# A change to a kernel

A Trainium2 kernel in Tile. Each change is traced through the code before it is run; then its result is given, and at the end why.

## The inputs

From the reference program:

~~~python
kernel_name = 'mk_cond_seq_d1_seqx_r2_beb6f3'
def setup_inputs(seed: int=0):
    np.random.seed(seed)
    _w = jnp.asarray
    def _rec_inputs():
        import jax
        import jax.numpy as jnp
        _rk = jax.random.key(seed)
        x = 1.648e-05 + 1 * jax.random.normal(jax.random.fold_in(_rk, 1), (2, 2048, 576), jnp.float32)
        _lenS = 2048 - jax.random.randint(jax.random.fold_in(_rk, 7), (2,), 0, max(1, 2048 // 4) + 1, jnp.int32)
        _lenS2 = 2048 - jax.random.randint(jax.random.fold_in(_rk, 8), (2,), 0, max(1, 2048 // 4) + 1, jnp.int32)
        cond_1152 = 0.00914911 + 1.00357 * jax.random.normal(jax.random.fold_in(_rk, 11), (2, 576), jnp.float32)
        return (x, cond_1152)
    x, cond_1152 = _rec_inputs()
    def _L0_cond_setup():
        import jax, jax.numpy as jnp
        import numpy as np
        HID = 576
        HEADS = 16
        HD = HID // HEADS
        MLP = int(HID * 4.0)
        def _ln(x, eps, gamma=None, beta=None):
            mu = jnp.mean(x, axis=-1, keepdims=True)
            var = jnp.mean(jnp.square(x - mu), axis=-1, keepdims=True)
            y = (x - mu) / jnp.sqrt(var + eps)
            if gamma is not None:
                y = y * gamma + beta
            return y
        key = jax.random.key(seed)
        ks = jax.random.split(key, 12)
        B, N, C = (8, 512, HID)
        s = lambda k, *sh: jax.random.normal(k, sh, dtype=jnp.float32) * 0.02
        return {'x': jax.random.normal(ks[0], (B, N, C), dtype=jnp.float32), 'c': jax.random.normal(ks[1], (B, C), dtype=jnp.float32), 'w_qkv': s(ks[2], C, 3 * C), 'b_qkv': jnp.zeros((3 * C,), jnp.float32), 'w_proj': s(ks[3], C, C), 'b_proj': jnp.zeros((C,), jnp.float32), 'qn_g': jnp.ones((HD,), jnp.float32), 'qn_b': jnp.zeros((HD,), jnp.float32), 'kn_g': jnp.ones((HD,), jnp.float32), 'kn_b': jnp.zeros((HD,), jnp.float32), 'w1': s(ks[4], C, MLP), 'b1': jnp.zeros((MLP,), jnp.float32), 'w2': s(ks[5], MLP, C), 'b2': jnp.zeros((C,), jnp.float32), 'w_ada': s(ks[6], C, 6 * C), 'b_ada': jnp.zeros((6 * C,), jnp.float32)}
    _L0_cond_all = _L0_cond_setup()
    _L0_cond_in = {k: v for k, v in _L0_cond_all.items() if k in ('w_qkv', 'b_qkv', 'w_proj', 'b_proj', 'qn_g', 'qn_b', 'kn_g', 'kn_b', 'w1', 'b1', 'w2', 'b2', 'w_ada', 'b_ada')}
    del _L0_cond_all
    return {'x': x, 'cond_1152': cond_1152, 'L0_cond_w_qkv': _L0_cond_in['w_qkv'], 'L0_cond_b_qkv': _L0_cond_in['b_qkv'], 'L0_cond_w_proj': _L0_cond_in['w_proj'], 'L0_cond_b_proj': _L0_cond_in['b_proj'], 'L0_cond_qn_g': _L0_cond_in['qn_g'], 'L0_cond_qn_b': _L0_cond_in['qn_b'], 'L0_cond_kn_g': _L0_cond_in['kn_g'], 'L0_cond_kn_b': _L0_cond_in['kn_b'], 'L0_cond_w1': _L0_cond_in['w1'], 'L0_cond_b1': _L0_cond_in['b1'], 'L0_cond_w2': _L0_cond_in['w2'], 'L0_cond_b2': _L0_cond_in['b2'], 'L0_cond_w_ada': _L0_cond_in['w_ada'], 'L0_cond_b_ada': _L0_cond_in['b_ada']}
~~~

## The kernel

This version passes the check below. Parts that the changes do not touch are left out, as marked.

~~~python
from contextlib import ExitStack, contextmanager
import concourse.bass as bass
import concourse.tile as tile
from concourse import mybir
from concourse.masks import make_identity
from concourse._compat import with_exitstack
F32 = mybir.dt.float32
I32 = mybir.dt.int32
AF = mybir.ActivationFunctionType
ALU = mybir.AluOpType
AX = mybir.AxisListType
PSUM = bass.MemoryType.PSUM
P = 128
BOUND = 32.0
FULL = 4
NKC = FULL + 1
# ... lines 17 to 38 left out
):
    nc = tc.nc
    B, N, C = x.shape
    MLP = w1.shape[1]
    HD = qn_g.shape[0]
    H = C // HD
    NT = N // P
    NPAIR = H // 2
    HALF = C // 2
    BLK = 512
    NBLK = N // BLK
    TPB = BLK // P
    NF = MLP // P
# ... lines 52 to 54 left out
    const = ctx.enter_context(tc.tile_pool(name="const", bufs=1))
    dram = ctx.enter_context(tc.tile_pool(name="dram", bufs=1, space=bass.MemoryType.DRAM))
    psum = {}
    @contextmanager
    def psum_pools():
        with (
            tc.tile_pool(name="ps_s", bufs=3, space=PSUM) as psum["s"],
            tc.tile_pool(name="ps_a", bufs=1, space=PSUM) as psum["a"],
        ):
            yield
    def s_tile():
        return psum["s"].tile([P, 2, 512], F32, tag="s", name="s")
    def acc_tile():
        return psum["a"].tile([P, 2, 512], F32, tag="acc", name="acc")
    def opened(name, bufs=1, side="left"):
        stack = ExitStack()
        pool = stack.enter_context(tc.tile_pool(name=name, bufs=bufs, side=side, reuse_waits="tile"))
        return pool, stack.close
    def opened_psum(**bufs):
        stack = ExitStack()
        for n, count in bufs.items():
            psum[n] = stack.enter_context(
                tc.tile_pool(name=f"ps_{n}", bufs=count, space=PSUM, reuse_waits="tile")
            )
        return stack.close
# ... lines 80 to 85 left out
    ident = const.tile([P, P], F32, name="ident")
# ... lines 87 to 94 left out
    with tc.tile_pool(name="bound", bufs=1, side="right") as bound:
# ... lines 96 to 109 left out
    mod = const.tile([P, 4, NKC, B], F32, name="mod")
# ... lines 111 to 130 left out
        ps = s_tile()[:, 0, :PART]
# ... lines 132 to 156 left out
    def feature_rows(pool, was, bb):
        ps = ada_rows(was)
        rows = pool.tile([P, 384], F32, name="rows", bufs=1)
# ... lines 160 to 181 left out
        ps = ada_rows(was)
# ... lines 183 to 205 left out
    with psum_pools(), tc.tile_pool(name="ada", bufs=2) as ada:
# ... lines 207 to 240 left out
    b1_sb = const.tile([P, NF], F32, name="b1_sb")
# ... lines 242 to 258 left out
        ps = s_tile()
# ... lines 260 to 264 left out
    def modulated(dst, src, which, b):
        t4, t1 = transposed(*src)
        for k in range(NKC):
            nc.scalar.activation(
                dst[:, k, :],
                t4[:, k * P : (k + 1) * P] if k < FULL else t1[:, :P],
                AF.Identity,
                bias=mod[:, which, k, b : b + 1],
                scale=mod[:, which + 1, k, b : b + 1],
            )
    def whole(outs, stationary, moving, first):
        for a in range(2):
            for k in range(FULL):
                nc.tensor.matmul(
                    outs[a],
                    stationary(k, a),
                    moving(k, a),
                    start=(first and k == 0),
                    stop=(not first and k == FULL - 1),
                )
    def halved(outs, stationary, moving, first):
        for a in range(2):
            r = slice(64 * a, 64 * a + 64)
            nc.tensor.matmul(
                outs[a], stationary(FULL, a)[r], moving(FULL, a)[r], start=first, stop=not first
            )
    def two_products(outs, stationary, moving, turn):
        parts = (whole, halved) if turn % 2 == 0 else (halved, whole)
        for part in parts:
            part(outs, stationary, moving, part is parts[0])
    def attention_inputs(b, qk, vt, vv):
        with tc.tile_pool(name=f"a1_{b}", bufs=1) as a1, tc.tile_pool(name=f"a2_{b}", bufs=3) as a2:
# ... lines 297 to 303 left out
            def normed(t):
                xt = a2.tile([P, C], F32, name="xt")
                nc.sync.dma_start(out=xt, in_=x[b, t * P : (t + 1) * P, :])
                xnt = a2.tile([P, NKC, P], F32, name="xnt")
                modulated(xnt, row_norm(a2, xt), 0, b)
                return xnt
            def products(t, xnt):
                for w in range(3):
# ... lines 312 to 318 left out
                    bias = halves(bq[:, w * C : (w + 1) * C])
# ... lines 320 to 329 left out
            def head_norm(t):
                both = qk[:, :, t, :].rearrange("p w (h d) -> p w h d", d=HD)
                sums = a2.tile([P, 2, H], F32, name="sums")
# ... lines 333 to 347 left out
            xnt = normed(0)
            for t in range(NT):
                ahead = normed(t + 1) if t + 1 < NT else None
                products(t, xnt)
                head_norm(t)
                xnt = ahead
    def attention(b, qk, vt):
        with tc.tile_pool(name=f"b1_{b}", bufs=1) as b1p, tc.tile_pool(name=f"b2_{b}", bufs=2) as b2p:
# ... lines 356 to 363 left out
            def by_feature(n, p, blk, dst, g):
                st = stage[n, blk % 2]
                src = qk[:, 1 if n == "k" else 0, blk * TPB : (blk + 1) * TPB, p * 2 * HD : (p + 1) * 2 * HD]
# ... lines 367 to 385 left out
            def largest(p, step):
                t, kq = divmod(step, NBLK)
                blk, i = divmod(t, TPB)
                if i == 0 and kq == 0:
                    maxima[p, blk] = b2p.tile([P, TPB, 2, NBLK], F32, name="mx", bufs=6)
# ... lines 391 to 401 left out
            def shifted_q(p, qb):
# ... lines 403 to 406 left out
                qt = b2p.tile([P, BLK], F32, name="qs")
                by_feature("m", p, qb, qt, "q")
                return qt
            def scores(p, qt, kc):
                ps = s_tile()
                for h in range(2):
                    r = slice(64 * h, 64 * h + 64)
# ... lines 414 to 416 left out
                pt = b2p.tile([P, 2, BLK], F32, name="pt", bufs=3)
                nc.scalar.activation(pt, ps, AF.Exp, scale=SCALE)
# ... lines 419 to 429 left out
            def finish(p, qb, acc):
                ot = b2p.tile([P, BLK], F32, name="ot")
                nc.scalar.copy(ot, acc)
                tp = s_tile()[:, 0, :]
                for i in range(TPB):
                    nc.tensor.transpose(tp[:, i * P : (i + 1) * P], ot[:, i * P : (i + 1) * P], ident)
                o4 = tp.rearrange("p (t h e) -> p t h e", t=TPB, h=2)
                inv = b2p.tile([P, TPB, 2], F32, name="inv")
                nc.vector.reciprocal(inv, o4[:, :, :, HD])
                dst = qk[:, 0, qb * TPB : (qb + 1) * TPB, p * 2 * HD : (p + 1) * 2 * HD]
                nc.vector.tensor_tensor(
                    dst.rearrange("p t (h d) -> p t h d", d=HD),
                    o4[:, :, :, 0:HD],
                    inv.unsqueeze(3).to_broadcast([P, TPB, 2, HD]),
                    ALU.mult,
                )
            steps = NBLK * NT
            for i in range(2 * NBLK):
# ... lines 448 to 450 left out
            for i in range(2 * NBLK):
                prepare(1, i)
            for p in range(NPAIR):
                behind = None
                for s in range(steps):
                    qb, kc = divmod(s, NT)
# ... lines 457 to 468 left out
                    if p + 2 < NPAIR and qb == NBLK - 1 and kc % 2 == 1:
                        prepare(p + 2, kc // 2)
                values(p, *behind)
                finish(p, NBLK - 1, behind[0])
    def projection(b, qk):
        with tc.tile_pool(name=f"c1_{b}", bufs=1) as c1, tc.tile_pool(name=f"c2_{b}", bufs=3) as c2:
            wp = c1.tile([P, NKC, C], F32, name="wp")
            load_rows(wp, w_proj)
            g1, gb1 = gate_rows(c1, 0, b), gate_rows(c1, 1, b)
            def by_feature(t):
                ott = c2.tile([P, NKC, P], F32, name="ott")
                tail = c2.tile([P, 2, 64], F32, name="tail")
                nc.gpsimd.tensor_copy(
                    tail, qk[:, 0, t, 512:576].unsqueeze(1).to_broadcast([P, 2, 64])
                )
                t4, t1 = transposed(qk[:, 0, t, 0:512], tail.rearrange("p a e -> p (a e)"))
                nc.scalar.copy(ott[:, 0:4, :].rearrange("p k n -> p (k n)"), t4)
                nc.scalar.copy(ott[:, 4, :], t1[:, :P])
                return ott
            ott = by_feature(0)
            for t in range(NT):
                xt = c2.tile([P, C], F32, name="xt")
                nc.sync.dma_start(out=xt, in_=x[b, t * P : (t + 1) * P, :])
                nc.gpsimd.tensor_tensor(xt, xt, gb1, ALU.add)
                ahead = by_feature(t + 1) if t + 1 < NT else None
                ps = s_tile()
                two_products(
                    [ps[:, a, :HALF] for a in range(2)],
                    lambda k, a: ott[:, k, :],
                    lambda k, a: wp[:, k, a * HALF : (a + 1) * HALF],
# ... lines 499 to 502 left out
                nc.vector.tensor_tensor(x1, x1, xt, ALU.add)
                nc.gpsimd.dma_start(out=x1_dram[b, t * P : (t + 1) * P, :], in_=x1)
                ott = ahead
    def block_of_any():
        gains_by_partition()
        with tc.tile_pool(name="ada_later", bufs=2) as ada:
# ... lines 509 to 511 left out
        with tc.tile_pool(name="qkv", bufs=1) as qkvp:
            for b in range(B):
# ... lines 514 to 519 left out
        with tc.tile_pool(name="m1", bufs=1) as m1, tc.tile_pool(name="m2", bufs=2) as m2:
            w1_sb = m1.tile([P, NKC, MLP], F32, name="w1_sb")
            for c in range(4):
                f = slice(c * C, (c + 1) * C)
                load_rows(w1_sb[:, :, f], w1[:, f])
            w2_sb = m1.tile([P, NF, C], F32, name="w2_sb")
            for c in range(3):
                f = slice(c * NF // 3, (c + 1) * NF // 3)
# ... lines 528 to 531 left out
            ht = m1.tile([P, NF, BLK], F32, name="ht")
            g2 = [gate_rows(m1, 2, b) for b in range(B)]
            gb2 = [gate_rows(m1, 3, b) for b in range(B)]
            def block_inputs(n):
                b, blk = divmod(n, NBLK)
                x1 = m2.tile([P, TPB, C], F32, name="x1")
                nc.sync.dma_start(
                    out=x1,
                    in_=x1_dram[b, blk * BLK : (blk + 1) * BLK, :].rearrange("(t p) c -> p t c", p=P),
                )
                xnt = m2.tile([P, NKC, BLK], F32, name="xnt")
                for i in range(TPB):
                    xn = row_norm(m2, x1[:, i, :])
                    modulated(xnt[:, :, i * P : (i + 1) * P], xn, 2, b)
                    nc.gpsimd.tensor_tensor(x1[:, i, :], x1[:, i, :], gb2[b], ALU.add)
                return x1, xnt
            nxt = block_inputs(0)
            for n in range(B * NBLK):
                b, blk = divmod(n, NBLK)
                x1, xnt = nxt
                for f2 in range(NF // 2):
                    ps = s_tile()
                    two_products(
                        [ps[:, j, :] for j in range(2)],
                        lambda k, j: w1_sb[:, k, (2 * f2 + j) * P : (2 * f2 + j + 1) * P],
                        lambda k, j: xnt[:, k, :],
                        f2,
                    )
                    for j in range(2):
                        f = 2 * f2 + j
                        nc.scalar.activation(ht[:, f, :], ps[:, j, :], AF.Gelu, bias=b1_sb[:, f : f + 1])
                if n + 1 < B * NBLK:
                    nxt = block_inputs(n + 1)
                for i in range(TPB):
                    ps = s_tile()
                    for a in range(2):
                        for f in range(NF):
                            nc.tensor.matmul(
                                ps[:, a, :HALF],
                                ht[:, f, i * P : (i + 1) * P],
                                w2_sb[:, f, a * HALF : (a + 1) * HALF],
                                start=(f == 0),
                                stop=(f == NF - 1),
                            )
                    y = m2.tile([P, C], F32, name="y")
                    nc.vector.tensor_tensor(halves(y), ps[:, :, :HALF], halves(g2[b]), ALU.mult)
                    nc.vector.tensor_tensor(y, y, x1[:, i, :], ALU.add)
                    t0 = blk * BLK + i * P
                    nc.gpsimd.dma_start(out=out[b, t0 : t0 + P, :], in_=y)
    def head_rows(first):
        at = first
        while at < first + HD:
            n = min(P - at % P, first + HD - at)
            yield at // P, at % P, at - first, n
            at += n
    def block_of_small():
        xs = {}
        def token_tiles(count):
            pool, close = opened("xs", side="right")
            more = [pool.tile([P, C + 64], F32, name=f"xt{i}") for i in range(count - 1)]
            xs.update(pool=pool, tiles=[*more, x_first])
            return close
        close_xs = token_tiles(5)
        outs, close_outs = opened("outs", side="right")
        qo = outs.tile([P, NKC, N], F32, name="qo")
        kv, close_kv = opened("kv")
        kr = kv.tile([P, NQK - NKC, N], F32, name="kr")
        vt = kv.tile([P, NT * H * HV + 64 - HV], F32, name="vt")
        vv = vt[:, 0 : NT * H * HV].rearrange("p (t h e) -> p t h e", t=NT, h=H)
        kts = [kv.tile([P, N], F32, name=f"kt{i}") for i in range(2)]
        qts = [kv.tile([P, BLK], F32, name=f"qt{i}") for i in range(3)]
# ... lines 603 to 606 left out
        den_dram = dram.tile([B, NPAIR, NBLK, 2, BLK], F32, name="den_dram")
        def chunk(c, cols):
            return qo[:, c, cols] if c < NKC else kr[:, c - NKC, cols]
        def take_heads(dst, first, cols):
            for h in range(2):
                for c, row, d, n in head_rows(first + h * HD):
                    nc.sync.dma_start(
                        out=dst[64 * h + d : 64 * h + d + n, :], in_=chunk(c, cols)[row : row + n, :]
                    )
        def take_k(p, blk=None):
            cols = slice(0, N) if blk is None else slice(blk * BLK, (blk + 1) * BLK)
            take_heads(kts[p % 2][:, cols], C + p * 2 * HD, cols)
        def take_q(p, qb):
            cols = slice(qb * BLK, (qb + 1) * BLK)
            take_heads(qts[(p * NBLK + qb) % 3], p * 2 * HD, cols)
        def last_chunk(dst, w, groups, f):
            src = w[512:576, :].rearrange("p (g a f) -> p g a f", g=groups, a=2)
            for a in range(2):
                nc.sync.dma_start(out=dst[64 * a : 64 * a + 64, :, :], in_=src[:, :, a, :])
        def input_weights():
            pool, close = opened("wq")
            wq = pool.tile([P, FULL, 3 * C], F32, name="wq")
            wq4 = pool.tile([P, 3, HALF], F32, name="wq4")
            bq = pool.tile([P, 3 * C], F32, name="bq")
            last_chunk(wq4, w_qkv, 3, HALF)
            for w in range(3):
                f = slice(w * C, (w + 1) * C)
# ... lines 634 to 636 left out
            return (wq, wq4, bq), close
        def tile_loaded(src, queue):
            xt = xs["tiles"].pop(0)
            xs["tiles"].append(xt)
            queue.dma_start(out=xt[:, :C], in_=src)
            return xt
        def tile_normed(xt):
            return rows_normed(xs["pool"], xt)
        def input_rows(b, t, queue):
            return tile_normed(tile_loaded(x[b, t * P : (t + 1) * P, :], queue))
        def input_by_feature(b, rows):
            xnt = xs["pool"].tile([P, NKC, P], F32, name="xnt", bufs=2)
            modulated(xnt, rows, 0, b)
            return xnt
        def inputs(b, weights, work, xnt, loaded):
            wq, wq4, bq = weights
            normed, squares = {}, {}
            def centred(both, w0=0, w1=2):
                part = both[:, w0 * C : w1 * C]
                heads = part.rearrange("p (h d) -> p h d", d=HD)
                n = (w1 - w0) * H
                sums = work.tile([P, 2 * H], F32, name="sums", bufs=2)
                nc.vector.tensor_reduce(sums[:, :n], heads, AX.X, ALU.add)
                nc.vector.tensor_scalar_mul(sums[:, :n], sums[:, :n], 1.0 / HD)
                nc.vector.tensor_tensor(
                    heads, heads, sums[:, :n].unsqueeze(2).to_broadcast([P, n, HD]), ALU.subtract
# ... lines 663 to 665 left out
                nc.scalar.activation(squares["sq"][:, w0 * C : w1 * C], part, AF.Square)
            def head_scale(t, both, parts=((0, 2),)):
                var = work.tile([P, 2 * H], F32, name="var")
                for w0, w1 in parts:
                    nc.vector.tensor_reduce(
                        var[:, w0 * H : w1 * H],
                        squares["sq"][:, w0 * C : w1 * C].rearrange("p (h d) -> p h d", d=HD),
                        AX.X,
                        ALU.add,
                    )
                nc.scalar.activation(var, var, AF.Sqrt, bias=eps5, scale=1.0 / HD)
# ... lines 677 to 679 left out
                nc.gpsimd.tensor_tensor(
                    heads, heads, inv.unsqueeze(2).to_broadcast([P, 2 * H, HD]), ALU.mult
                )
                normed[t] = both
            def by_feature(t, parts, all_on_vector=False):
                both = normed.pop(t)
# ... lines 686 to 688 left out
                for c, ps in enumerate(parts):
                    nc.tensor.transpose(ps, both[:, c * P : (c + 1) * P], ident)
                for c, ps in [*enumerate(parts)][::-1]:
                    dst = chunk(c, slice(t * P, (t + 1) * P))
                    if c < 4 and not all_on_vector:
                        nc.scalar.activation(
                            dst, ps, AF.Identity, bias=bias_qk[:, c : c + 1], scale=gain_qk[:, c : c + 1]
                        )
                    else:
                        nc.vector.tensor_scalar(
                            dst, ps, gain_qk[:, c : c + 1], bias_qk[:, c : c + 1], ALU.mult, ALU.add
                        )
                if t % TPB == TPB - 1:
                    if t == TPB - 1:
                        take_q(0, 0)
                    take_k(0, t // TPB)
            def next_rows(t):
                return tile_normed(loaded.pop(0)) if loaded else input_rows(b, t, nc.sync)
            rows = next_rows(1)
            before = None
            for t in range(NT):
                both = work.tile([P, 2 * C], F32, name="both", bufs=3)
                for w in range(3):
                    ps = s_tile()
                    two_products(
                        [ps[:, a, :HALF] for a in range(2)],
                        lambda k, a: xnt[:, k, :],
                        lambda k, a: (
                            wq[:, k, w * C + a * HALF : w * C + (a + 1) * HALF] if k < FULL else wq4[:, w, :]
# ... lines 718 to 720 left out
                    bias = halves(bq[:, w * C : (w + 1) * C])
                    if w < 2:
                        nc.vector.tensor_tensor(
                            halves(both[:, w * C : (w + 1) * C]), ps[:, :, :HALF], bias, ALU.add
# ... lines 725 to 727 left out
                    else:
                        heads = "p a (h d) -> p a h d"
                        nc.vector.tensor_tensor(
                            vv[:, t, :, 0:HD].rearrange("p (a h) d -> p a h d", a=2),
                            ps[:, :, :HALF].rearrange(heads, d=HD),
                            bias.rearrange(heads, d=HD),
                            ALU.add,
                        )
                    if w == (1 if t % 2 == 0 else 0):
                        if t + 1 < NT:
                            ahead = input_by_feature(b, rows)
                        if t >= 2:
                            by_feature(t - 2, [s_tile(), s_tile()])
                        if t + 2 < NT:
                            rows = next_rows(t + 2)
# ... lines 743 to 748 left out
                before, xnt = both, ahead
            return lambda t, spare: by_feature(t, [spare, s_tile()], True)
        def attend(b, pool, hooks):
            def scores(p, qb, kc):
                ps = s_tile()
                for c in range(2):
                    for h in range(2):
                        r = slice(64 * h, 64 * h + 64)
                        k0 = kc * P + 64 * c
                        nc.tensor.matmul(
                            ps[64 * c : 64 * c + 64, h, :],
                            kts[p % 2][r, k0 : k0 + 64],
                            qts[(p * NBLK + qb) % 3][r, :],
# ... lines 762 to 764 left out
                pt = pool.tile([P, 2, BLK], F32, name="pt", bufs=3)
                nc.scalar.activation(pt, ps, AF.Exp, scale=SCALE)
                return pt
            def values(p, acc, pt, kc):
                for h in range(2):
                    for c in range(2):
                        r = slice(64 * c, 64 * c + 64)
# ... lines 772 to 779 left out
            def finish(p, qb, acc):
                ot = pool.tile([P, BLK], F32, name="ot", bufs=2)
                nc.vector.tensor_copy(ot, acc[:, 0, :])
                nc.vector.tensor_tensor(ot, acc[:, 1, :], ot, ALU.add)
                den = pool.tile([P, BLK], F32, name="den", bufs=2)
                for h in range(2):
                    sums = den_dram[b, p, qb, h, :]
                    nc.sync.dma_start(out=sums.unsqueeze(0), in_=ot[64 * h + HD : 64 * h + HD + 1, :])
                    nc.sync.dma_start(out=den[64 * h : 64 * h + 64, :], in_=sums.partition_broadcast(64))
                nc.vector.reciprocal(den, den)
                nc.vector.tensor_tensor(ot, ot, den, ALU.mult)
                cols = slice(qb * BLK, (qb + 1) * BLK)
                for h in range(2):
                    for c, row, d, n in head_rows((2 * p + h) * HD):
                        for r in (row,) if c < FULL else (row, row + 64):
                            nc.sync.dma_start(
                                out=qo[r : r + n, c, cols], in_=ot[64 * h + d : 64 * h + d + n, :]
                            )
            steps = [(p, qb, kc) for p in range(NPAIR) for qb in range(NBLK) for kc in range(NT)]
            behind = None
            for p, qb, kc in [*steps, (None, None, None)]:
# ... lines 801 to 803 left out
                if kc == 6 and (p, qb) != (NPAIR - 1, NBLK - 1):
                    take_q(*((p, qb + 1) if qb + 1 < NBLK else (p + 1, 0)))
# ... lines 806 to 815 left out
        def output_weights(b):
            pool, close = opened("wp", side="right")
            wp = pool.tile([P, FULL, C], F32, name="wp")
            wp4 = pool.tile([P, 1, HALF], F32, name="wp4")
            nc.sync.dma_start(out=wp, in_=w_proj[0:512, :].rearrange("(k p) f -> p k f", p=P))
            last_chunk(wp4, w_proj, 1, HALF)
            return (wp, wp4, gate_rows(pool, 0, b), gate_rows(pool, 1, b), pool), close
        def outputs(b, weights, between, scratch):
            wp, wp4, g1, gb1, pool = weights
            x1s = {}
            def residual(t):
                if t < NT:
                    x1s[t] = scratch[t % len(scratch)]
                    nc.gpsimd.dma_start(out=x1s[t], in_=x[b, t * P : (t + 1) * P, :])
            def biased(t):
                if t < NT:
                    nc.gpsimd.tensor_tensor(x1s[t], x1s[t], gb1, ALU.add)
            def evicted(ts):
                for t in ts:
                    product = pool.tile([P, C], F32, name="product", bufs=2)
                    nc.vector.tensor_tensor(halves(product), tiles[t % 4][:, :, :HALF], halves(g1), ALU.mult)
                    products.append((t, product))
            def summed():
                while products:
                    t, product = products.pop(0)
                    x1 = x1s.pop(t)
                    nc.vector.tensor_tensor(x1, x1, product, ALU.add)
# ... lines 843 to 845 left out
            def placed(t):
                for do in between.get(t, ()):
# ... lines 848 to 853 left out
            for t0 in range(0, NT, 4):
                tiles, sums = [], []
                for t in range(t0, t0 + 4):
                    if t < t0 + 2:
                        placed(t)
                    ps = s_tile()
                    tiles.append(ps)
                    sums.append((
                        [ps[:, a, :HALF] for a in range(2)],
                        lambda k, a, t=t: qo[:, k, t * P : (t + 1) * P],
                        lambda k, a: wp[:, k, a * HALF : (a + 1) * HALF] if k < FULL else wp4[:, 0, :],
                    ))
                    if t < t0 + 2:
                        whole(*sums[-1], True)
                summed()
                for i, sum_ in enumerate(sums):
                    halved(*sum_, i >= 2)
                evicted((t0, t0 + 1))
                placed(t0 + 2)
                summed()
                whole(*sums[2], False)
                evicted((t0 + 2,))
                placed(t0 + 3)
                whole(*sums[3], False)
                evicted((t0 + 3,))
            summed()
        close_psum = opened_psum(s=4)
        xnt = input_by_feature(0, (x_first[:, :512], x_first[:, 512:]))
        loaded = [tile_loaded(x[0, t * P : (t + 1) * P, :], nc.sync) for t in (1, 2)]
        weights, close_weights = input_weights()
        for b in range(B):
            work, close_work = opened("work", side="right")
            with tc.manual_schedule(engines={mybir.EngineType.DVE}):
                last_inputs = inputs(b, weights, work, xnt, loaded)
            close_weights()
            att, close_att = opened("att")
            close_psum()
            close_psum = opened_psum(a=2, s=2)
            opening = {}
            def spare_taken():
                opening["spare"] = acc_tile()
            def last_inputs_done():
                last_inputs(NT - 1, opening["spare"])
                close_work()
            def ada_opened():
                opening["ada"], opening["close"] = opened("ada_later", 2, side="right")
                opening["was"] = ada_weights(opening["ada"], GATES[0])
            def ada_gates():
                gates(opening["ada"], opening["was"], *GATES)
                opening["was"] = ada_weights(opening["ada"], LATER[0])
                opening["biases"] = feature_biases(opening["ada"], LATER[0], nc.sync)
            def ada_feature_rows():
                opening["rows"] = feature_rows(opening["ada"], opening["was"], opening["biases"])
            def ada_features():
                features(opening["rows"], LATER[1])
                opening["close"]()
            def output_opened():
                opening["wp"] = output_weights(b)
            hooks = {
                (0, 0, 0): spare_taken,
                (0, 0, 2): lambda: last_inputs(NT - 2, opening["spare"]),
                (0, 0, 5): last_inputs_done,
                (4, 0, 4): output_opened,
            }
            if b == 0:
                hooks |= {
                    (0, 2, 4): ada_opened,
                    (1, 0, 9): ada_gates,
                    (2, 0, 9): ada_feature_rows,
                    (2, 0, 12): ada_features,
                }
            attend(b, att, hooks)
            close_att()
            close_psum()
            close_psum = opened_psum(s=4)
            wp, close_wp = opening["wp"]
            if b + 1 < B:
                weights, close_weights = input_weights()
                between = {
                    9: [lambda: opening.update(rows=input_rows(b + 1, 0, nc.scalar))],
                    14: [lambda: opening.update(xnt=input_by_feature(b + 1, opening["rows"]))],
                }
                outputs(b, wp, between, [kr[:, c, a * 640 : a * 640 + C] for c in range(4) for a in range(3)])
                xnt = opening["xnt"]
# ... lines 938 to 1012 stand in the diff
                (5, part(0, 0), part(0, 1), ALU.add),
                (6, part(1, 0), part(0, 0), ALU.subtract),
                (7, part(0, 1), part(1, 1), ALU.subtract),
                (1, part(0, 0), part(1, 1), ALU.add),
            ):
                stationary[m] = hs.tile([P, HF, P], F32, name=f"as{m}")
                nc.vector.tensor_tensor(stationary[m], x_, y_, op)
            xr = []
            for t in range(2):
                xr.append(hs.tile([P, C], F32, name="xr", bufs=2))
                nc.sync.dma_start(out=xr[t], in_=x1_dram[b, t0 + t * P : t0 + (t + 1) * P, :])
                nc.gpsimd.tensor_tensor(xr[t], xr[t], gate_bias, ALU.add)
            y = [hs.tile([P, 2, HALF], F32, name="y", bufs=3) for _ in range(2)]
            c00, c01, c10, c11 = y[0][:, 0, :], y[0][:, 1, :], y[1][:, 0, :], y[1][:, 1, :]
            ms = {}
            for pair in ((3, 4), (2, 5), (6, 7), (1,)):
                ps = s_tile()
                for a, m in enumerate(pair):
                    ms[m] = ps[:, a, :HALF]
                    for f in range(HF):
                        nc.tensor.matmul(
                            ms[m], stationary[m][:, f, :], ws[m][:, f, :], start=(f == 0), stop=(f == HF - 1)
                        )
# ... lines 1036 to 1052 stand in the diff
                rows = y[t].rearrange("p a f -> p (a f)")
# ... lines 1054 to 1083 stand in the diff
        with tc.manual_schedule(engines={mybir.EngineType.PE}):
            block_of_small()
    with branch.Else():
        with psum_pools():
            block_of_any()
def kernel(**inputs):
    import numpy as _np
    import concourse.bacc as _bacc
    import concourse.tile as _tile
    from concourse import mybir as _mybir
    from concourse.bass_utils import run_bass_kernel_spmd as _run
    given = {k.removeprefix("L0_cond_"): _np.asarray(v) for k, v in inputs.items()}
    c = given["x"].shape[2]
    laid_out = {
        "x": given["x"],
        "cond_t": given["cond_1152"].T,
        **{n: given[n] for n in ("w_qkv", "b_qkv", "w_proj", "b_proj", "qn_g", "qn_b", "kn_g", "kn_b", "w1")},
        "b1_t": given["b1"].reshape(-1, 128).T,
        **{n: given[n] for n in ("w2", "b2", "w_ada", "b_ada")},
        "b_ada_t": given["b_ada"].reshape(6, c).T,
    }
    nc = _bacc.Bacc("TRN2", target_bir_lowering=False, num_devices=1)
    arrays, args = {}, []
    for name, a in laid_out.items():
        a = _np.ascontiguousarray(a)
        arrays[f"in_{name}_dram"] = a
        args.append(nc.dram_tensor(f"in_{name}_dram", a.shape, _mybir.dt.from_np(a.dtype), kind="ExternalInput").ap())
    args.append(nc.dram_tensor("out_0_dram", given["x"].shape, _mybir.dt.float32, kind="ExternalOutput").ap())
    with _tile.TileContext(nc) as tc:
        dit_block(tc, *args)
    r = _run(nc, [arrays], core_ids=[0])
    return r.results[0]["out_0_dram"]
~~~

## The check

Each version is built for the chip and then run in the instruction-level simulator with its race detector on. The run must end, and the outputs must be finite and agree with the reference within bounds. A version can fail by a data race, a semaphore race, a deadlock, NaN or inf, wrong values, a read of memory that it has not written, or a refusal by the build. The simulator fills memory that was never written with NaN and refuses most reads of bytes that still belong to an earlier tile. Tile gives a tile its slot at its first write; tiles of one tag take their slots in the order in which the code first writes them, while other ready work may be reordered; a deadlock over slots is found when the kernel is built. The race detector takes semaphore waits and drains, with what follows from them, as order. Queue order serves between TensorE's matmuls and transposes, except in the row-tile case below; on another engine it does not order a compute instruction's write after an earlier compute instruction's read, whatever the distance. It also counts as data races, when nothing orders them, two engines on one PSUM bank and 32-partition quadrant, reads included; two matmuls from different row tiles of one tiling mode into one bank and quadrant; and two Pool instructions in which different Q7 cores both read or both write the same 16 partitions, the cores being counted from each operand's start partition. A wait on an engine's compute instruction covers its earlier compute instructions. Most reads of SBUF or PSUM bytes last written under another tensor's name are refused, padding included.

## Change 1, to the kernel above

~~~diff
--- before.py
+++ after.py
@@ -938,75 +938,206 @@
                 close_wp()
         close_kv()
         HF = NF // 2
+        MH = MLP // 2
+        PAIR = 2 * P
+        NB = B * NBLK
+        NG = BLK // PAIR
+        gelus = [dram.tile([NG, P, NF, PAIR], F32, name=f"gelu{n}") for n in range(NB)]
+        mx, close_mx = opened("mx")
+        xnts = [mx.tile([P, NKC, BLK], F32, name=f"xnt{i}") for i in range(2)]
         mw, close_mw = opened("mw")
-        w1_sb = mw.tile([P, FULL, MLP], F32, name="w1_sb")
-        w14 = mw.tile([P, HF, P], F32, name="w14")
-        last_chunk(w14, w1, HF, P)
-        for c in range(4):
-            f = slice(c * C, (c + 1) * C)
-            nc.sync.dma_start(out=w1_sb[:, :, f], in_=w1[0:512, f].rearrange("(k p) f -> p k f", p=P))
-        mx, close_mx = opened("mx")
-        xnts = {}
-        hs, close_hs = opened("hs")
-        ht = hs.tile([P, NF, BLK], F32, name="ht")
+        wb = mw.tile([P, 7, 2, MH], F32, name="wb")
+        slot = {1: 0, 2: 2, 3: 3, 4: 6, 5: 4, 6: 5, 7: 1}
+        wr = [mw.tile([P, MH], F32, name=f"wr{i}") for i in range(2)]
+        for i, f in ((0, 0), (1, 1)):
+            nc.sync.dma_start(out=wr[0][64 * i : 64 * i + 64, :], in_=w1[512:576, f * MH : (f + 1) * MH])
+        for i, f in ((0, 1), (1, 0)):
+            nc.sync.dma_start(out=wr[1][64 * i : 64 * i + 64, :], in_=w1[512:576, f * MH : (f + 1) * MH])
+        for i, (k, f) in enumerate(((0, 0), (0, 1), (1, 0), (1, 1))):
+            nc.sync.dma_start(
+                out=wb[:, i],
+                in_=w1[k * PAIR : (k + 1) * PAIR, f * MH : (f + 1) * MH].rearrange("(k p) f -> p k f", p=P),
+            )
+        weight_sums = [
+            lambda: nc.vector.tensor_tensor(wr[1][64:128, :], wr[0][64:128, :], wr[1][64:128, :], ALU.subtract),
+            lambda: nc.vector.tensor_tensor(wb[:, 4], wb[:, 1], wb[:, 0], ALU.subtract),
+            lambda: nc.vector.tensor_tensor(wb[:, 1], wb[:, 3], wb[:, 1], ALU.subtract),
+            lambda: nc.vector.tensor_tensor(wb[:, 5], wb[:, 3], wb[:, 4], ALU.subtract),
+            lambda: nc.vector.tensor_tensor(wb[:, 6], wb[:, 5], wb[:, 2], ALU.subtract),
+        ]
         def mlp_loaded(n, i, queue):
             b, blk = divmod(n, NBLK)
             t0 = blk * BLK + i * P
             return tile_loaded(x1_dram[b, t0 : t0 + P, :], queue)
-        def mlp_rows(n, i, queue):
-            return tile_normed(mlp_loaded(n, i, queue))
-        def mlp_by_feature(n, i, rows):
-            if i == 0:
-                xnts[n] = mx.tile([P, NKC, BLK], F32, name="xnt")
-            modulated(xnts[n][:, :, i * P : (i + 1) * P], rows, 2, n // NBLK)
         first, between = {}, {}
         for i in range(TPB):
-            between.setdefault(2 * i + 8, []).append(lambda i=i: mlp_by_feature(0, i, first[i]))
+            cols = slice(i * P, (i + 1) * P)
+            between.setdefault(2 * i + 8, []).append(
+                lambda i=i, cols=cols: modulated(xnts[0][:, :, cols], first[i], 2, 0)
+            )
             between.setdefault(2 * i + 5, []).append(lambda i=i: first.update({i: mlp_loaded(0, i, nc.scalar)}))
             between.setdefault(2 * i + 7, []).append(lambda i=i: first.update({i: tile_normed(first[i])}))
+        for i, t in enumerate((6, 8, 10, 12, 14)):
+            between.setdefault(t, []).append(weight_sums[i])
         in_order = tc.manual_schedule(engines={mybir.EngineType.DVE})
         in_order.__enter__()
-        room = ht.rearrange("p f n -> p (f n)")
-        outputs(B - 1, wp, between, [room[:, i * 640 : i * 640 + C] for i in range(12)])
+        scratch, close_scratch = opened("scratch")
+        outputs(B - 1, wp, between, [scratch.tile([P, C], F32, name=f"x1_{i}") for i in range(12)])
+        close_scratch()
         close_wp()
         close_outs()
         close_xs()
+        close_psum()
         close_xs = token_tiles(3)
         m2, close_m2 = opened("m2", side="right")
         ws = {m: m2.tile([P, HF, HALF], F32, name=f"ws{m}") for m in (2, 5, 3, 4, 1, 6, 7)}
+        hidden = [m2.tile([P, NF, PAIR], F32, name="hidden0")]
+        m1, close_m1 = opened("m1")
+        ss = {m: m1.tile([P, 2, PAIR], F32, name=f"s{m}") for m in (1, 2, 4)}
+        stack = ExitStack()
+        banks = stack.enter_context(tc.tile_pool(name="ps_m", bufs=1, space=PSUM, reuse_waits="tile"))
+        ps_m = [banks.tile([P, 3, 512], F32, name=f"m{i}") for i in range(2)]
+        ps_m1 = banks.tile([P, 2, PAIR], F32, name="one")
+        ps_t = banks.tile([P, 512], F32, name="t")
+        def token_sums(n):
+            a = xnts[n % 2]
+            a00, a01, a10, a11 = (a[:, 2 * k : 2 * k + 2, t * PAIR : (t + 1) * PAIR] for t in range(2) for k in range(2))
+            nc.vector.tensor_tensor(ss[1], a10, a11, ALU.add)
+            nc.vector.tensor_tensor(ss[2], ss[1], a00, ALU.subtract)
+            nc.vector.tensor_tensor(a10, a00, a10, ALU.subtract)
+            nc.vector.tensor_tensor(ss[4], a01, ss[2], ALU.subtract)
+        def sums_of(side):
+            flat = ps_m[side].rearrange("p b c -> p (b c)")
+            return {m: flat[:, i * PAIR : (i + 1) * PAIR] for i, m in enumerate((4, 2, 6, 3, 5, 7))} | {
+                1: ps_m1[:, side, :]
+            }
+        def whole_part(n, f, side, first):
+            a = xnts[n % 2]
+            t = [slice(0, PAIR), slice(PAIR, BLK)]
+            moving = {
+                1: lambda k: a[:, k, t[0]],
+                2: lambda k: a[:, 2 + k, t[0]],
+                3: lambda k: ss[4][:, k, :],
+                4: lambda k: a[:, 2 + k, t[1]],
+                5: lambda k: ss[1][:, k, :],
+                6: lambda k: ss[2][:, k, :],
+                7: lambda k: a[:, k, t[1]],
+            }
+            out_m = sums_of(side)
+            for m in (2, 4, 5, 6, 7, 3, 1):
+                for k in range(2):
+                    nc.tensor.matmul(
+                        out_m[m],
+                        wb[:, slot[m], k, f * P : (f + 1) * P],
+                        moving[m](k),
+                        start=k == 0 and (m == 1 or (first and m in (2, 5, 6))),
+                        stop=k == 1 and (m == 1 or (not first and m in (4, 7, 3))),
+                    )
+        def halved_part(n, f, side, first):
+            a = xnts[n % 2]
+            out_m = sums_of(side)
+            for i, (m0, m1_) in enumerate(((2, 7), (3, 4))):
+                for h, m in enumerate((m0, m1_)):
+                    r = slice(64 * h, 64 * h + 64)
+                    nc.tensor.matmul(
+                        out_m[m],
+                        wr[i][r, f * P : (f + 1) * P],
+                        a[r, FULL, h * PAIR : (h + 1) * PAIR],
+                        start=first and m in (2, 7, 3),
+                        stop=not first and m in (4, 7, 3),
+                    )
+        def gelu_stored(n, f, side):
+            cs = m1.tile([P, 5, PAIR], F32, name="cs", bufs=2)
+            flat = ps_m[side].rearrange("p b c -> p (b c)")
+            two = lambda i: flat[:, i * PAIR : (i + 2) * PAIR].rearrange("p (a c) -> p a c", a=2)
+            nc.scalar.copy(cs[:, 4, :], ps_m1[:, side, :])
+            nc.vector.tensor_tensor(
+                cs[:, 0:5:4, :], two(1), cs[:, 4:5, :].to_broadcast([P, 2, PAIR]), ALU.add
+            )
+            nc.vector.tensor_tensor(
+                cs[:, 2:4, :], two(4), cs[:, 4:5, :].to_broadcast([P, 2, PAIR]), ALU.add
+            )
+            nc.vector.tensor_tensor(cs[:, 1, :], cs[:, 3, :], flat[:, 0:PAIR], ALU.subtract)
+            nc.vector.tensor_tensor(cs[:, 2:4, :], cs[:, 2:4, :], two(3), ALU.add)
+            for i in range(2):
+                part = cs[:, 2 * i : 2 * i + 2, :]
+                g = i * HF + f
+                nc.scalar.activation(part, part, AF.Gelu, bias=b1_sb[:, g : g + 1])
+                nc.sync.dma_start(out=gelus[n][:, :, g, :].rearrange("t p c -> p t c"), in_=part)
+        def ahead(job):
+            n, f = divmod(job, HF)
+            def at(offset):
+                m, g = divmod(job - offset, HF)
+                return (m + 1, g // 2) if m + 1 < NB and g % 2 == 0 and g // 2 < TPB else None
+            if todo := at(-1):
+                rows_ahead[todo] = mlp_loaded(*todo, nc.gpsimd)
+            if todo := at(0):
+                rows_ahead[todo] = tile_normed(rows_ahead[todo])
+            for offset, chunks in ((1, range(FULL)), (2, (FULL,))):
+                if todo := at(offset):
+                    m, i = todo
+                    src, tail = rows_ahead[todo] if offset == 1 else rows_ahead.pop(todo)
+                    for k in chunks:
+                        nc.tensor.transpose(
+                            ps_t[:, k % FULL * P : (k % FULL + 1) * P],
+                            src[:, k * P : (k + 1) * P] if k < FULL else tail,
+                            ident,
+                        )
+                    for k in chunks:
+                        nc.scalar.activation(
+                            xnts[m % 2][:, k, i * P : (i + 1) * P],
+                            ps_t[:, k % FULL * P : (k % FULL + 1) * P],
+                            AF.Identity,
+                            bias=mod[:, 2, k, m // NBLK : m // NBLK + 1],
+                            scale=mod[:, 3, k, m // NBLK : m // NBLK + 1],
+                        )
         for m, k, n in ((2, 0, 0), (5, 1, 1), (3, 0, 1), (4, 1, 0)):
             quarter = w2[k * HF * P : (k + 1) * HF * P, n * HALF : (n + 1) * HALF]
             nc.sync.dma_start(out=ws[m], in_=quarter.rearrange("(f p) c -> p f c", p=P))
-        def first_product(n):
-            xnt = xnts.pop(n)
-            for g in range(0, HF, 4):
-                sums = []
-                for f2 in range(g, min(g + 4, HF)):
-                    ps = s_tile()
-                    sums.append((
-                        [ps[:, j, :] for j in range(2)],
-                        lambda k, j, f2=f2: (
-                            w1_sb[:, k, (2 * f2 + j) * P : (2 * f2 + j + 1) * P] if k < FULL else w14[:, f2, :]
-                        ),
-                        lambda k, j: xnt[:, k, :],
-                    ))
-                early, late = sums[:2], sums[2:]
-                for sum_ in early:
-                    whole(*sum_, True)
-                for i, sum_ in enumerate(sums):
-                    halved(*sum_, i >= 2)
-                for sum_ in late:
-                    whole(*sum_, False)
-                for i, (outs, _, _) in enumerate(sums):
-                    for j in range(2):
-                        f = 2 * (g + i) + j
-                        nc.scalar.activation(ht[:, f, :], outs[j], AF.Gelu, bias=b1_sb[:, f : f + 1])
-        def second_product(n, g, gate, gate_bias, early, between):
-            early(0)
-            b, blk = divmod(n, NBLK)
-            t0 = blk * BLK + 2 * g * P
+        later_sums = [
+            lambda: nc.vector.tensor_tensor(ws[6], ws[2], ws[3], ALU.add),
+            lambda: nc.vector.tensor_tensor(ws[3], ws[3], ws[5], ALU.subtract),
+            lambda: nc.vector.tensor_tensor(ws[7], ws[4], ws[5], ALU.add),
+            lambda: nc.vector.tensor_tensor(ws[4], ws[4], ws[2], ALU.subtract),
+            lambda: nc.vector.tensor_tensor(ws[1], ws[2], ws[5], ALU.add),
+        ]
+        def hidden_loaded(q):
+            n, g = divmod(q, NG)
+            nc.sync.dma_start(out=hidden[q % len(hidden)], in_=gelus[n][g])
+        rows_ahead = {}
+        rows_ahead[1, 0] = mlp_loaded(1, 0, nc.gpsimd)
+        token_sums(0)
+        for job in range(0, NB * HF, 2):
+            (n0, f0), (n1, f1) = divmod(job, HF), divmod(job + 1, HF)
+            ahead(job)
+            whole_part(n0, f0, 0, True)
+            ahead(job + 1)
+            if f1 == 0:
+                token_sums(n1)
+            halved_part(n0, f0, 0, False)
+            halved_part(n1, f1, 1, True)
+            gelu_stored(n0, f0, 0)
+            whole_part(n1, f1, 1, False)
+            if f1 == HF - 1 and n1 + 1 < NB:
+                token_sums(n1 + 1)
+            gelu_stored(n1, f1, 1)
+            if job % 4 == 2 and job > 2 * HF and later_sums:
+                later_sums.pop(0)()
+            if job == 4 * HF:
+                hidden_loaded(0)
+        stack.close()
+        for close in (close_m1, close_mw, close_mx):
+            close()
+        close_psum = opened_psum(s=4)
+        hs, close_hs = opened("hs")
+        hidden += [hs.tile([P, NF, PAIR], F32, name=f"hidden{i}") for i in (1, 2)]
+        for q in (1, 2):
+            hidden_loaded(q)
+        def second_product(q, gate, gate_bias):
+            b, t0 = divmod(q * PAIR, N)
+            ht = hidden[q % len(hidden)]
             def part(t, k):
-                return ht[:, k * HF : (k + 1) * HF, (2 * g + t) * P : (2 * g + t + 1) * P]
+                return ht[:, k * HF : (k + 1) * HF, t * P : (t + 1) * P]
             stationary = {3: part(0, 0), 4: part(1, 1)}
             for m, x_, y_, op in (
                 (2, part(1, 0), part(1, 1), ALU.add),
@@ -1036,17 +1167,16 @@
                 if pair == (3, 4):
                     nc.vector.tensor_copy(c01, ms[3])
                     nc.vector.tensor_copy(c10, ms[4])
-                    early(1)
                 elif pair == (2, 5):
                     nc.vector.tensor_tensor(c00, c10, ms[5], ALU.subtract)
                     nc.vector.tensor_tensor(c11, c01, ms[2], ALU.subtract)
                     nc.vector.tensor_tensor(c10, c10, ms[2], ALU.add)
                     nc.vector.tensor_tensor(c01, c01, ms[5], ALU.add)
-                    between(0)
                 elif pair == (6, 7):
                     nc.vector.tensor_tensor(c11, c11, ms[6], ALU.add)
                     nc.vector.tensor_tensor(c00, c00, ms[7], ALU.add)
-                    between(1)
+            if q + 3 < NB * NG:
+                hidden_loaded(q + 3)
             nc.vector.tensor_tensor(c00, ms[1], c00, ALU.add)
             nc.vector.tensor_tensor(c11, ms[1], c11, ALU.add)
             for t in range(2):
@@ -1054,30 +1184,14 @@
                 nc.vector.tensor_tensor(rows, rows, gate, ALU.mult)
                 nc.vector.tensor_tensor(rows, rows, xr[t], ALU.add)
                 nc.gpsimd.dma_start(out=out[b, t0 + t * P : t0 + (t + 1) * P, :], in_=rows)
-        def mlp_block(n, gate, gate_bias):
-            first_product(n)
-            for g in range(2):
-                rows = {}
-                def early(i):
-                    if n + 1 < B * NBLK:
-                        rows[i] = mlp_rows(n + 1, 2 * g + i, nc.sync)
-                def between(i):
-                    if n + 1 < B * NBLK:
-                        mlp_by_feature(n + 1, 2 * g + i, rows[i])
-                second_product(n, g, gate, gate_bias, early, between)
-        nc.vector.tensor_tensor(ws[6], ws[2], ws[3], ALU.add)
-        nc.vector.tensor_tensor(ws[3], ws[3], ws[5], ALU.subtract)
-        nc.vector.tensor_tensor(ws[7], ws[4], ws[5], ALU.add)
-        nc.vector.tensor_tensor(ws[4], ws[4], ws[2], ALU.subtract)
-        nc.vector.tensor_tensor(ws[1], ws[2], ws[5], ALU.add)
         for b in range(B):
             gate, gate_bias = (hs.tile([P, C], F32, name=f"gate{i}") for i in range(2))
             for i, g in enumerate((gate, gate_bias)):
                 nc.sync.dma_start(out=g, in_=gate_dram[2 + i, b, :].partition_broadcast(P))
-            for blk in range(NBLK):
-                mlp_block(b * NBLK + blk, gate, gate_bias)
+            for q in range(b * NBLK * NG, (b + 1) * NBLK * NG):
+                second_product(q, gate, gate_bias)
         in_order.__exit__(None, None, None)
-        for close in (close_psum, close_m2, close_xs, close_hs, close_mx, close_mw):
+        for close in (close_psum, close_hs, close_m2, close_xs):
             close()
     is_small = nc.values_load(small_sb[0:1, 0:1], min_val=0, max_val=1)
     with tc.If(is_small > 0) as branch:
~~~

### Trace

1. The hunks.
- Hunk 1: the first MLP product becomes a seven-product Winograd scheme. New DRAM tiles `gelus[n]` [2,128,18,256]; SBUF `xnts` (two [P,5,512]), `wb` [P,7,2,1152], `wr` (two [P,1152]), `scratch` (12 x [P,576]), `hidden0`, `ss`, `cs`; PSUM pool `ps_m` with `m0`, `m1` (3 banks each), `one` (1), `t` (1). New functions `token_sums`, `whole_part`, `halved_part`, `gelu_stored`, `ahead`, a job loop over 72 jobs; `second_product(q)` reads `hidden[q % 3]`.
- Hunk 2: `early`/`between` calls go; `hidden_loaded(q + 3)` comes in.
- Hunk 3: `mlp_block` and the `ws` sums go; q loop; new close order.

2. Constants: NF=18, HF=9, MH=1152, NB=8, NG=2. PSUM: 3+3+1+1 = 8 banks, after `close_psum()` frees the four `s` tiles. It fits exactly.

3. Algebra. Weights: wb0=B11, wb1=B12, wb2=B21, wb3=B22. Sums: wb4=B12-B11=T1; wb1 becomes B22-B12=T3 (after T1 read it); wb5=B22-T1=T2; wb6=T2-B21=T4. `slot`: P1 B11, P2 B21, P3 B22, P4 T4, P5 T1, P6 T2, P7 T3. The comprehension gives a00=A11, a01=A12, a10=A21, a11=A22. ss1=S1, ss2=S1-A11=S2, a10 becomes A11-A21=S3, ss4=A12-S2=S4. `moving`: P1 A11, P2 A12, P3 S4, P4 A22, P5 S1, P6 S2, P7 S3 (`a[:, k, t[1]]`, in place). All match Winograd.

4. Layout: flat order (4,2,6,3,5,7): bank 0 holds P4,P2; bank 1 P6,P3; bank 2 P5,P7. `gelu_stored`: cs4=P1; `two(1)`=(P2,P6) to slots 0 and 4: cs0=P1+P2=C11, cs4=U2. In1 is slot 4 broadcast while slot 4 is the second output: it is read element by element before it is written. `two(4)`=(P5,P7): cs2=U4, cs3=U3. cs1=U3-P4=C21. `two(3)`=(P3,P5): cs2=C12, cs3=C22. Part 0 = (C11,C21) with bias f, part 1 = (C12,C22) with bias 9+f. Each VectorE op has one PSUM input.

5. Tail, K rows 512..575. wr0: low R0, high R1; wr1: low R1, high becomes R1-R0. P2 += tail0·R0 (C11 correct), P3 += tail0·R1 (C12 correct), P7 += tail1·R1 (C22 gets tail1·R1), P4 += tail1·(R1-R0), so C21 gets R1-(R1-R0)=R0. Chunk 4 holds the tail on both halves through `rows_normed`'s tail; those lines are left out, and `halved` uses `[r]` on both halves, consistent with it.

6. Written-bits, side 0 (whole first). Order 2,4,5,6,7,3,1; start at k=0 for 2 (bank 0), 5 (bank 2), 6 (bank 1). P4, P7, P3 find cleared bits and overwrite, then add. The halved matmuls carry no start and add. The Trainium skill, PSUM — Partial Sum Buffer, gives exactly this idiom: start only on the first matmul in the bank, groups on disjoint columns.

7. Side 1 (halved first): order 2,7,3,4; start on 2 (bank 0), 7 (bank 2), 3 (bank 1); P4 overwrites on cleared bits. Whole without start: 2,4,7,3 add; 5 and 6 overwrite on bits cleared by 7 and 3. P1: start at k=0 per side clears the `one` bank bits; the other side's group is already complete, data kept. Values hold.

8. Row tiles in `halved_part`. Each matmul has K=64: h=0 is row tile 0, h=1 row tile 64, all M=128, so all four quadrants. For side 0: P2 (tile 0, bank 0), P7 (tile 64, bank 2), P3 (tile 0, bank 1), P4 (tile 64, bank 0). Do two different row tiles meet in one bank? P2 at row tile 0 and P4 at row tile 64 both write bank 0 of `ps_m[side]`, columns 256:512 and 0:256.

9. What orders them? Between them stand only P7 and P3, TensorE instructions of the same tiling mode. Tile gives two TensorE instructions queue order only; no semaphore wait is produced, since P4's inputs (`wr[1]`, `xnts[0]`) came long before and are not produced after P2. The check states that queue order does not serve across row tiles and counts two matmuls from different row tiles of one mode into one bank and quadrant as a race. The PSUM page agrees: disjoint columns do not help. In the passing `halved`, a=0 always writes bank 0 of an `s` tile and a=1 bank 1, so one bank never saw both row tiles. Here it does, at job 0: `halved_part(0, 0, 0, False)`, and again for side 1, and on every job. One reservation: on side 0, P4 could carry a wait from the tracker only if another engine touched the bank in between, and none does before `gelu_stored`.

10. Earlier faults? `weight_sums[0]` has both inputs at partition 64: same quadrant, legal. Hooks t=6..14 are reached by `placed` for every t. Order at t: load 2i+5, norm 2i+7, modulate 2i+8, last 14; all under 16. `x1_dram` rows of batch 0 were written in the first `outputs`.

11. `ahead`: `at(-1)` at job j takes g=(j+1) mod 9. Job 8: m=1,g=0, loads (2,0). Job 0: j+1=1, odd, none; (1,0) is preloaded by hand. Job 0 `at(1)`: divmod(-1,9)=(-1,8), g//2=4, None; `at(2)`: (-1,7), odd. Tile i of block m+1: load at 9m+2i-1, norm 9m+2i, transpose 9m+2i+1, tail 9m+2i+2, last 9m+8. It writes `xnts[(m+1)%2]`, the idle buffer. `token_sums(1)`: job pair (8,9), f1=0, after `ahead(9)` and `whole_part(0,8)`, so `ss` is free; pair (16,17): f1=8, `token_sums(2)` follows `whole_part(1,8)`. `halved_part(0,8)` reads `xnts[0]` chunk 4; block 2 writes it at job 11. `rows_normed` buffer counts are left out.

12. `later_sums`: jobs 22,26,30,34,38, five in order. `hidden_loaded(0)` at job 36, after block 0 is stored. `hidden` ring: q+3 reloads slot q%3 after the last matmul of q is traced.

13. Space in the job phase, per partition: xnts 20,480; wb 64,512; wr 9,216; ws 72,576; hidden0 18,432; ss 6,144; cs 10,240; total 201,600 B, about 197 KiB. Token tiles 2 x 2,560 more plus `x_first`, norm scratch and `const` are not printable; the total is close to about 208 KiB and cannot be formed. Pool closes are in stack order per side: m1, mw, mx; hs, m2, xs.

14. Weighing. Algebra, bits and indices close. A build refusal for SBUF space is possible but cannot be shown from printed lines. The row-tile conflict of step 9, P2 against P4 in bank 0 with queue order only, recurs on every job and schedule. The forecast is a data race at the first `halved_part`.

Verdict before the run: it fails with a data race (chance of passing: 30 in 100).

### Result

The version failed with a data race.

~~~text
PsumBankConflict: PSUM bank conflict (core 0): PE WRITE(m0_16487) and the earlier PE WRITE(m0_16487) both use PSUM bank 0, partitions 0-31, and nothing orders them: the earlier instruction is PE instruction #10026 and engine PE is only synchronized with PE instructions through #10007. PSUM collision: two Tensor Engine matmuls from different row tiles (stationary operands at SBUF partitions 0 and 64, tiling mode 64x128) write the same PSUM bank quadrant (partitions 0-127 and 0-127) without ordering. The PE array runs different row tiles of one tiling mode concurrently; on trn2 this is NRT error 1004 (PSUM_COLLISION) at 4 or more fp32 columns per matmul and silently wrong sums at 1-2 columns.
Prior Instruction I-16534 :  PE Matmult wait:S[DMAHW1_49]>=1520 out=[dt.float32@m0_16487_set+256:[[1536, 128], [1, 256]]] in=[dt.float32@xnt0_16055_set+2048:[[2560, 64], [1, 256]], dt.float32@wr0_16061_set:[[1152, 64], [1, 128]]] start_tensor_calc=False stop_tensor_calc=False tile_size=(64, 128) tile_position=(0, 0)  update:S[PE_49]++1
Current Instruction I-16537 :  PE Matmult out=[dt.float32@m0_16487_set:[[1536, 128], [1, 256]]] in=[dt.float32@xnt0_16055_set+166144:[[2560, 64], [1, 256]], dt.float32@wr1_16062_set+73728:[[1152, 64], [1, 128]]] start_tensor_calc=False stop_tensor_calc=True tile_size=(64, 128) tile_position=(64, 0)  update:S[PE_49]+=2
~~~

## Trying a fix

Step 9 found this fault: the message pairs P2 (I-16534, row tile 0, `m0` offset 256) with P4 (I-16537, row tile 64, offset 0) in one bank. A repair must give each bank one row tile; reordering `sums_of` does so for both sides without extra waits.

~~~diff
--- before.py
+++ after.py
@@ -1009,5 +1009,5 @@
         def sums_of(side):
             flat = ps_m[side].rearrange("p b c -> p (b c)")
-            return {m: flat[:, i * PAIR : (i + 1) * PAIR] for i, m in enumerate((4, 2, 6, 3, 5, 7))} | {
+            return {m: flat[:, i * PAIR : (i + 1) * PAIR] for i, m in enumerate((2, 6, 3, 5, 7, 4))} | {
                 1: ps_m1[:, side, :]
             }
@@ -1031,6 +1031,6 @@
                         wb[:, slot[m], k, f * P : (f + 1) * P],
                         moving[m](k),
-                        start=k == 0 and (m == 1 or (first and m in (2, 5, 6))),
-                        stop=k == 1 and (m == 1 or (not first and m in (4, 7, 3))),
+                        start=k == 0 and (m == 1 or (first and m in (2, 4, 5))),
+                        stop=k == 1 and (m == 1 or (not first and m in (6, 7, 3))),
                     )
         def halved_part(n, f, side, first):
@@ -1045,5 +1045,5 @@
                         a[r, FULL, h * PAIR : (h + 1) * PAIR],
                         start=first and m in (2, 7, 3),
-                        stop=not first and m in (4, 7, 3),
+                        stop=not first and m in (2, 3, 4),
                     )
         def gelu_stored(n, f, side):
@@ -1053,11 +1053,11 @@
             nc.scalar.copy(cs[:, 4, :], ps_m1[:, side, :])
             nc.vector.tensor_tensor(
-                cs[:, 0:5:4, :], two(1), cs[:, 4:5, :].to_broadcast([P, 2, PAIR]), ALU.add
+                cs[:, 0:5:4, :], two(0), cs[:, 4:5, :].to_broadcast([P, 2, PAIR]), ALU.add
             )
             nc.vector.tensor_tensor(
-                cs[:, 2:4, :], two(4), cs[:, 4:5, :].to_broadcast([P, 2, PAIR]), ALU.add
+                cs[:, 2:4, :], two(3), cs[:, 4:5, :].to_broadcast([P, 2, PAIR]), ALU.add
             )
-            nc.vector.tensor_tensor(cs[:, 1, :], cs[:, 3, :], flat[:, 0:PAIR], ALU.subtract)
-            nc.vector.tensor_tensor(cs[:, 2:4, :], cs[:, 2:4, :], two(3), ALU.add)
+            nc.vector.tensor_tensor(cs[:, 1, :], cs[:, 3, :], flat[:, 5 * PAIR : 6 * PAIR], ALU.subtract)
+            nc.vector.tensor_tensor(cs[:, 2:4, :], cs[:, 2:4, :], two(2), ALU.add)
             for i in range(2):
                 part = cs[:, 2 * i : 2 * i + 2, :]
~~~

The banks become (P2, P6), (P3, P5) and (P7, P4), so their half products use row tiles 0, 0 and 64 alone. Whole-first starts on 2, 5 and 4; halved-first still starts on 2, 3 and 7; each bank's last matmul stops it. The reads keep adjacent pairs, and no space is added. The risk is a second fault later in the job loop or in `second_product`, hidden until now; the printed lines show none. Chance of passing: 77 in 100.

The patched version passed the check.

The run confirms that the reordered banks remove the conflict and that the moved starts, stops and reads give right values; the patched version was not run on a chip. The patch cures the fault: both sides keep one row tile per bank, no wait is added, and the seven products and the alternation of row tiles stay. The run tested all hunks together, so none is proven alone. The "must" of the try is too strong: a wait between P2 and P4 that covers the write of P2 would order the pair as well.

## Why change 1 failed

The rule comes from the message and the Trainium skill, PSUM — Partial Sum Buffer: different row tiles of one tiling mode may not write one bank and quadrant without synchronization, and queue order is not enough. Before the change, `outs[a]` in `halved` gave each row tile its own bank.

A chip is exposed too (not run): both sources give error 1004 at 4 or more columns; these write 256.

The trace in hindsight. Steps 8 and 9 decided it. Step 9's claim that the pair has queue order only holds: the message says that nothing orders them, the current instruction, P4, carries no wait, and the `wait:S[DMAHW1_49]>=1520` of the prior one stands before P2 and orders nothing between them. The space doubt of step 13 (201,600 B, recounted) is settled: the build accepted it. Steps 5 and 11 rested on left-out `rows_normed` lines; the patched version keeps that reliance, and it passed.

To carry over. When matmuls that write one PSUM bank take their operands from parts of the 128 rows, list the bank, quadrants and row tile of each matmul and check that no bank and quadrant is written from two row tiles of one tiling mode with only queue order between them.
